# A change to a kernel

A Trainium2 kernel in raw Bass. Each change is traced through the code before it is run; then its result is given, and at the end why.

## The inputs

From the reference program:

~~~python
kernel_name = 'mk_adaln_ffn_d1_seqx_r4_145234'
_drawn_inputs = setup_inputs
def setup_inputs(seed: int=0):
    np.random.seed(seed)
    _w = jnp.asarray
    def _rec_inputs():
        import jax
        import jax.numpy as jnp
        _rk = jax.random.key(seed)
        x = -7.109e-05 + 0.9999 * jax.random.normal(jax.random.fold_in(_rk, 1), (128, 64, 1024), jnp.float32)
        _lenS = 64 - jax.random.randint(jax.random.fold_in(_rk, 7), (128,), 0, max(1, 64 // 4) + 1, jnp.int32)
        _lenS2 = 64 - jax.random.randint(jax.random.fold_in(_rk, 8), (128,), 0, max(1, 64 // 4) + 1, jnp.int32)
        itok_B_0_15 = jax.random.randint(jax.random.fold_in(_rk, 11), (128,), 0, 16, jnp.int32)
        return (x, itok_B_0_15)
    x, itok_B_0_15 = _rec_inputs()
    def _L0_cond_setup():
        import jax, jax.numpy as jnp
        import numpy as np
        NUM_CONDITIONS = 16
        IN_CH = 64
        OUT_CH = 64
        B = 64
        T = 1024
        key = jax.random.key(seed)
        k_x, k_w, k_c = jax.random.split(key, 3)
        x = jax.random.normal(k_x, (B, IN_CH, T), dtype=jnp.float32)
        bound = float(np.sqrt(6.0 / IN_CH))
        weights = jax.random.uniform(k_w, (NUM_CONDITIONS, IN_CH, OUT_CH), dtype=jnp.float32, minval=-bound, maxval=bound)
        condition = jax.random.randint(k_c, (B,), 0, NUM_CONDITIONS, dtype=jnp.int64)
        return {'x': x, 'weights': weights, 'condition': condition}
    _L0_cond_all = _L0_cond_setup()
    _L0_cond_in = {k: v for k, v in _L0_cond_all.items() if k in ('weights',)}
    del _L0_cond_all
    def _L0_ffn_setup():
        import jax, jax.numpy as jnp
        import numpy as np
        C_CLAMP = 0.5
        EPS = 1e-06
        key = jax.random.key(seed)
        ks = jax.random.split(key, 6)
        B_, S, D, O, R, E = (4, 512, 1024, 1024, 16, 8)
        x = jax.random.normal(ks[0], (B_, S, D), dtype=jnp.float32)
        W = jax.random.normal(ks[1], (O, D), dtype=jnp.float32) * (1.0 / np.sqrt(D))
        b = jax.random.normal(ks[2], (O,), dtype=jnp.float32) * 0.01
        A = jax.random.normal(ks[3], (E, D, R), dtype=jnp.float32) * (1.0 / np.sqrt(D))
        Bm = jax.random.normal(ks[4], (E, R, O), dtype=jnp.float32) * (1.0 / np.sqrt(R))
        p_scores = jax.random.uniform(ks[5], (E,), dtype=jnp.float32)
        return {'x': x, 'W': W, 'b': b, 'A': A, 'B': Bm, 'p_scores': p_scores}
    _L0_ffn_all = _L0_ffn_setup()
    _L0_ffn_in = {k: v for k, v in _L0_ffn_all.items() if k in ('W', 'b', 'A', 'B', 'p_scores')}
    del _L0_ffn_all
    return {'x': x, 'itok_B_0_15': itok_B_0_15, 'L0_cond_weights': _L0_cond_in['weights'], 'L0_ffn_W': _L0_ffn_in['W'], 'L0_ffn_b': _L0_ffn_in['b'], 'L0_ffn_A': _L0_ffn_in['A'], 'L0_ffn_B': _L0_ffn_in['B'], 'L0_ffn_p_scores': _L0_ffn_in['p_scores']}
def setup_inputs(seed=0):
    import zlib
    import numpy as np
    out = dict(_drawn_inputs(seed))
    spreads = {}
    factors = {'L0_ffn_b': 8.0}
    for name, (base, spread) in spreads.items():
        noise = np.random.default_rng([zlib.crc32(name.encode()), seed]).standard_normal(out[name].shape)
        drawn = base * np.exp(spread * noise) if base else spread * noise
        out[name] = jnp.asarray(drawn.astype(out[name].dtype))
    for name, factor in factors.items():
        out[name] = (out[name] * factor).astype(out[name].dtype)
    return out
~~~

## The kernel

This version passes the check below. Parts that the changes do not touch are left out, as marked.

~~~python
import concourse.bass as bass
from concourse import mybir
from contextlib import ExitStack
def conditioned_clamped_low_rank_linear_kernel(
    nc: bass.Bass,
    x: bass.AP,
    condition: bass.AP,
    cond_w: bass.AP,
    w: bass.AP,
    b: bass.AP,
    a: bass.AP,
    bm: bass.AP,
    p_scores: bass.AP,
    out: bass.AP,
):
    fp32 = mybir.dt.float32
    fp32r = mybir.dt.float32r
    bf16 = mybir.dt.bfloat16
    i32 = mybir.dt.int32
    ALU = mybir.AluOpType
    ACT = mybir.ActivationFunctionType
    B, C, D = x.shape
    E = cond_w.shape[1]
    _, X, R = a.shape
    P = 128
    PER = P // C
    TILES = B // PER
    PAIRS = TILES // 2
    KC = D // P
    HC = KC // 2
    H = D // 2
    XR = X * R
    WARM = 8
    STEPS = PAIRS // 2
    CLAMP, EPS = 0.5, 1e-6
    W11, W21, W22, T1, T2, T3, T4 = range(7)
    W12 = T4
    W_ORDER = (W11, W12, W21, W22)
    T_ORDER = (T4, T2, T1, T3)
    S1, S2, S3, S4 = range(4)
    S_ORDER = (S2, S3, S1, S4)
    assert (C * PER, XR, H, D % P, TILES % 4) == (P, P, 512, 0, 0) and STEPS >= 3
    x_tiles = x.rearrange("(n q) c t -> n (q c) t", q=PER)
    out_tiles = out.rearrange("(n q) c t -> n (q c) t", q=PER)
    w_blocks = {n: w[h * H:(h + 1) * H, o * H:(o + 1) * H].rearrange("(k p) o -> k p o", p=P)
                for n, h, o in ((W11, 0, 0), (W12, 0, 1), (W21, 1, 0), (W22, 1, 1))}
    ctx = ExitStack()
    with ctx:
        def sb(name, shape, dt):
            return ctx.enter_context(nc.sbuf_tensor(name, shape, dt))
        def pb(name, shape):
            return ctx.enter_context(nc.psum_tensor(name, shape, fp32))
        def sem(name):
            return ctx.enter_context(nc.semaphore(name))
        with ExitStack() as loaded:
            w_hi_raw, w_lo_raw = (loaded.enter_context(nc.sbuf_tensor(name, [P, 7, HC, H], fp32))
                                  for name in ("w_hi_raw", "w_lo_raw"))
            a_lo_raw = loaded.enter_context(nc.sbuf_tensor("a_lo_raw", [P, KC, XR], fp32))
            b_lo_raw = loaded.enter_context(nc.sbuf_tensor("b_lo_raw", [P, D], fp32))
# ... lines 60 to 65 left out
        bias = sb("bias", [P, 3, H], fp32)
        mixer = sb("mixer", [P, 2, P], fp32)
        x_in = sb("x_in", [P, 4, D], fp32)
# ... lines 69 to 76 left out
        z0 = sb("z0", [P, 2, D], fp32)
        z1 = sb("z1", [P, D], fp32)
        squares = sb("squares", [P, D], bf16)
        cond_ids = sb("cond_ids", [1, B], i32)
        stats = sb("stats", [P, 24], fp32)
        half = stats[:, 0:1]
        p_col = stats[:, 1:2]
        table_out = stats[:, 2:3]
        z11_sq, z12_sq = stats[:, 3:4], stats[:, 4:5]
        def stat(n, r):
            return stats[:, 6 + 2 * n + r:7 + 2 * n + r]
        Z_SQ, M_SQ, NORM_Z, NORM_M, TWICE_M, HALF_OVER_M, GAMMA = range(7)
        lo, up_ = slice(0, H), slice(H, D)
        idle = squares[:, lo]
        raw11 = w_hi_raw[:, T1, :, :]
# ... lines 92 to 97 left out
        b_raw = b_lo_raw[:, :]
# ... lines 99 to 102 left out
        m_ps = pb("m_ps", [P, D])
        u_ps = pb("u_ps", [P, H])
        m_last_ps = mix_ps[:, :, :].rearrange("p h n -> p (h n)")
        x_loaded = [sem(f"x_loaded{s}") for s in range(4)]
        mixer_loaded = [sem(f"mixer_loaded{r}") for r in range(2)]
        out0_stored = sem("out0_stored")
        out1_stored = sem("out1_stored")
        w_loaded = {n: [sem(f"w{name}_{k}_loaded") for k in range(HC)]
                    for n, name in ((W11, "11"), (W12, "12"), (W21, "21"), (W22, "22"))}
        ids_loaded = sem("ids_loaded")
        a_loaded = sem("a_loaded")
        bm_loaded = sem("bm_loaded")
        p_loaded = sem("p_loaded")
# ... lines 116 to 118 left out
        mixer_zeroed = sem("mixer_zeroed")
        bias_difference_ready = sem("bias_difference_ready")
# ... lines 121 to 132 left out
        bm_scaled = sem("bm_scaled")
        b_hi_ready = sem("b_hi_ready")
        b_lo_ready = sem("b_lo_ready")
        mix_done = sem("mix_done")
# ... lines 137 to 151 left out
        z12_ready = sem("z12_ready")
        z21_ready = sem("z21_ready")
        z22_ready = sem("z22_ready")
        z11_squared = sem("z11_squared")
        z12_squared = sem("z12_squared")
        z1_squared = sem("z1_squared")
        m_squared = [sem(f"m{r}_squared") for r in range(2)]
        z0_sum_ready = sem("z0_sum_ready")
        norm_z_ready = [sem(f"norm_z{r}_ready") for r in range(2)]
        norm_m_ready = [sem(f"norm_m{r}_ready") for r in range(2)]
        residual0_ready = sem("residual0_ready")
        residual1_ready = sem("residual1_ready")
# ... lines 164 to 166 left out
        m_done = [sem(f"m{r}_done") for r in range(2)]
        twice_m_ready = [sem(f"twice_m{r}_ready") for r in range(2)]
        over_m_ready = [sem(f"over_m{r}_ready") for r in range(2)]
        gamma_ready = [sem(f"gamma{r}_ready") for r in range(2)]
        out0_ready = sem("out0_ready")
        out1_ready = sem("out1_ready")
        def steps(engine, step):
            step(0, True, False)
            with engine.Fori(1, STEPS - 1) as i:
                step(i, False, False)
            step(STEPS - 1, False, True)
        def halves(t, h):
            return 2 * t + h + 1
        def s_count(p, n):
            return 4 * (p - 1) + S_ORDER.index(n) + 1
        def w_count(n, k):
            return HC * W_ORDER.index(n) + k + 1
        def t_count(n, g):
            return 2 * T_ORDER.index(n) + g + 1
        def chunks(operand, g):
            return operand[:, 2 * g:2 * g + 2, :]
        def y_part(tile, r, h):
            return tile[:, h * HC:(h + 1) * HC, r * P:(r + 1) * P]
        def mixed(h):
            return mix_ps[:, h, :].rearrange("p (k n) -> p k n", k=HC)
        def mixed_1(h):
            return m_ps[:, h * H:(h + 1) * H].rearrange("p (k n) -> p k n", k=HC)
        def first_condition(engine, t, q):
            n = t * PER + q
            return engine.value_load(condition.rearrange("(o n) -> o n", o=1)[:, n:n + 1], min_val=0, max_val=E - 1)
        def first_mixer(t, q):
            return mixer[q * C:(q + 1) * C, t, q * C:(q + 1) * C]
        def cond_block(e):
            return cond_w[:, bass.ds(e, 1), :].rearrange("c e d -> c (e d)")
        def s_raw(n):
            return {S1: s14[:, 0, :, :], S4: s14[:, 1, :, :], S2: s23[:, 0, :, :], S3: s23[:, 1, :, :]}[n]
        block = ctx.enter_context(nc.Block())
        @block.sync
        def _(sp):
            def load_mixer(t, r):
                for q in range(PER):
                    e = sp.value_load(cond_ids[0:1, bass.ds(t * PER + q, 1)], min_val=0, max_val=E - 1)
                    sp.dma_start(mixer[q * C:(q + 1) * C, r, q * C:(q + 1) * C],
                                 cond_w[:, bass.ds(e, 1), :].rearrange("c e d -> c (e d)")
                                 ).then_inc(mixer_loaded[r], 16)
            def load_w(n, chunks_of_w=range(HC)):
                for k in chunks_of_w:
                    sp.dma_start(raw[n][:, k, :], w_blocks[n][k]).then_inc(w_loaded[n][k], 16)
            sp.dma_start(x_in[:, 0, :], x_tiles[0]).then_inc(x_loaded[0], 16)
            sp.wait_ge(mixer_zeroed, 1)
            sp.dma_start(first_mixer(0, 0), cond_block(first_condition(sp, 0, 0))).then_inc(mixer_loaded[0], 16)
            sp.dma_start(x_in[:, 1, :], x_tiles[1]).then_inc(x_loaded[1], 16)
            sp.dma_start(first_mixer(1, 0), cond_block(first_condition(sp, 1, 0))).then_inc(mixer_loaded[1], 16)
            load_w(W11, (2, 3))
            load_w(W12)
            sp.dma_start(cond_ids[:, :], condition.rearrange("(o n) -> o n", o=1)).then_inc(ids_loaded, 16)
            load_w(W21)
            sp.dma_start(a_raw, a.rearrange("(k p) e r -> p k (e r)", p=P)).then_inc(a_loaded, 16)
            load_w(W22)
            sp.dma_start(p_col, p_scores.rearrange("(e o) -> e o", o=1).unsqueeze(1)
                         .to_broadcast([X, R, 1])).then_inc(p_loaded, 16)
            sp.dma_start(b_raw, bm.rearrange("e r o -> (e r) o")).then_inc(bm_loaded, 16)
            sp.dma_start(bias[:, 0:2, :], b.rearrange("(o h n) -> o h n", o=1, h=2).to_broadcast([P, 2, H])
                         ).then_inc(bias_loaded, 16)
            for r in range(2):
                sp.dma_start(x_in[:, 2 + r, :], x_tiles[2 + r]).then_inc(x_loaded[2 + r], 16)
            sp.wait_ge(ids_loaded, 16)
            for r in range(2):
                sp.wait_ge(mix_done, halves(r, 1))
                load_mixer(2 + r, r)
            def step(i, first, last):
                for j in range(2):
                    p = 2 * i + j
                    opening, closing = first and j == 0, last and j == 1
                    if opening:
                        continue
                    if not closing:
                        sp.wait_ge(residual1_ready, p)
                        sp.dma_start(x_in[:, 2 * (1 - j) + 1, :], x_tiles[2 * p + 3]
                                     ).then_inc(x_loaded[2 * (1 - j) + 1], 16)
                        sp.wait_ge(mix_done, halves(2 * p + 1, 1))
                        load_mixer(2 * p + 3, 1)
                    sp.wait_ge(out1_ready, p)
                    sp.dma_start(out_tiles[2 * p - 1], z1[:, :]).then_inc(out1_stored, 16)
                    if not closing:
                        sp.wait_ge(residual0_ready, 2 * p)
                        sp.dma_start(x_in[:, 2 * (1 - j), :], x_tiles[2 * p + 2]
                                     ).then_inc(x_loaded[2 * (1 - j)], 16)
                        load_mixer(2 * p + 2, 0)
                    sp.wait_ge(out0_ready, p)
                    sp.dma_start(out_tiles[2 * p - 2], z0[:, 1 - j, :]).then_inc(out0_stored, 16)
            steps(sp, step)
            sp.wait_ge(out1_ready, PAIRS)
            sp.dma_start(out_tiles[TILES - 1], z1[:, :]).then_inc(out1_stored, 16)
            for h, c in enumerate((lo, up_)):
                sp.wait_ge(out0_ready, PAIRS + h)
                sp.dma_start(out_tiles[TILES - 2][:, c], z0[:, 1, c]).then_inc(out0_stored, 16)
            sp.wait_ge(out0_stored, 16 * (PAIRS + 1))
            sp.wait_ge(out1_stored, 16 * PAIRS)
        @block.gpsimd
        def _(pool):
            def make_s1(p):
                pool.wait_ge(s2_made, p)
                nc.gpsimd.tensor_tensor(s14[:, 0, :, :], s23[:, 0, :, :], s14[:, 0, :, :], ALU.add).then_inc(s1_made, 1)
            def make_s4(p):
                pool.wait_ge(s2_made, p)
                nc.gpsimd.tensor_tensor(s14[:, 1, :, :], s14[:, 1, :, :], s23[:, 0, :, :],
                                        ALU.subtract).then_inc(s4_made, 1)
            def residual1(p, slot):
                pool.wait_ge(z1_squared, p + 1)
                nc.gpsimd.tensor_tensor(z1[:, :], z1[:, :], x_in[:, slot, :], ALU.add).then_inc(residual1_ready, 1)
            def residual0(p, par, h):
                cols = slice(h * H, (h + 1) * H)
                pool.wait_ge(z12_squared if h else z11_squared, p + 1)
                nc.gpsimd.tensor_tensor(z0[:, par, cols], z0[:, par, cols], x_in[:, 2 * par, cols],
                                        ALU.add).then_inc(residual0_ready, 1)
            def norm_z0(p):
                pool.wait_ge(z11_squared, p + 1)
                pool.wait_ge(z12_squared, p + 1)
                nc.gpsimd.tensor_tensor(stat(Z_SQ, 0), z11_sq, z12_sq, ALU.add).then_inc(z0_sum_ready, 1)
                pool.wait_ge(z0_sum_ready, p + 1)
                nc.gpsimd.tensor_tensor(stat(NORM_Z, 0), stat(Z_SQ, 0), half, ALU.pow).then_inc(norm_z_ready[0], 1)
            def norm_z1(p):
                pool.wait_ge(z1_squared, p + 1)
                nc.gpsimd.tensor_tensor(stat(NORM_Z, 1), stat(Z_SQ, 1), half, ALU.pow).then_inc(norm_z_ready[1], 1)
            def norm_m(p, r):
                pool.wait_ge(m_squared[r], p + 1)
                nc.gpsimd.tensor_tensor(stat(NORM_M, r), stat(M_SQ, r), half, ALU.pow).then_inc(norm_m_ready[r], 1)
            nc.gpsimd.memset(squares[:, :], 0.0).then_inc(idle_set, 1)
            nc.gpsimd.memset(half, 0.5).then_inc(half_set, 1)
            pool.wait_ge(half_set, 1)
            def step(i, first, last):
                for j in range(2):
                    p = 2 * i + j
                    opening = first and j == 0
                    if first and j == 1:
                        norm_z1(0)
                        norm_m(0, 1)
                        norm_z0(0)
                    elif not opening:
                        norm_z1(p - 1)
                        residual1(p - 1, 2 * (1 - j) + 1)
                        norm_m(p - 1, 1)
                        make_s1(p)
                        norm_z0(p - 1)
                        residual0(p - 1, 1 - j, 1)
                        make_s4(p)
                    if not opening:
                        residual0(p, j, 0)
                        norm_m(p - 1, 0)
            steps(pool, step)
            norm_z1(PAIRS - 1)
            norm_m(PAIRS - 1, 1)
            norm_m(PAIRS - 1, 0)
            norm_z0(PAIRS - 1)
        @block.scalar
        def _(act):
            def split_w(n, chunks_of_w=range(HC)):
                for k in chunks_of_w:
                    act.wait_ge(w_loaded[n][k], 16)
                    nc.scalar.copy(w_hi[:, n, k, :], raw[n][:, k, :]).then_inc(w_hi_ready, 1)
            def split_t(n, g):
                act.wait_ge({T1: t1_made, T2: t2_made, T3: t3_made, T4: t4_made}[n], g + 1)
                if n == T4:
                    act.wait_ge(plain_done, 4)
                elif n == T1:
                    act.wait_ge(w_lo_ready, w_count(W11, HC - 1))
                elif n == T3:
                    act.wait_ge(t_lo_ready, t_count(T4, g))
                nc.scalar.copy(chunks(w_hi[:, n, :, :], g), chunks(raw_t[n], g)).then_inc(t_hi_ready, 1)
            def split_y(t, r, h, source=mixed):
                act.wait_ge(mix_done, halves(t, h))
                nc.scalar.copy(y_part(y_hi, r, h), source(h)).then_inc(y_hi_ready, 1)
            def copy_y(p, h, first):
                if not first:
                    act.wait_ge(s_lo_ready, s_count(p - 1, S4 if h else S1))
                nc.scalar.copy(s14[:, h, :, :], mixed(h)).then_inc(y_copied, 1)
            def split_s(p, n, first=False):
                act.wait_ge({S1: s1_made, S2: s2_made, S3: s3_made, S4: s4_made}[n], p)
                if not first:
                    act.wait_ge(p_done[{S1: 5, S2: 6, S3: 7, S4: 3}[n]], p - 1)
                nc.scalar.copy(s_hi[:, n, :, :], s_raw(n)).then_inc(s_hi_ready, 1)
            def split_u(p, first):
                act.wait_ge(u_done, p + 1)
                if not first:
                    act.wait_ge(m_done[0], p)
                nc.scalar.copy(u_hi[:, :], u_ps[:, 0:2 * P]).then_inc(u_hi_ready, 1)
            def square_z11(p, par, opening):
                act.wait_ge(z11_ready, p + 1)
                if not opening:
                    act.wait_ge(z12_squared, p)
                    act.wait_ge(z0_sum_ready, p)
                nc.scalar.activation(squares[:, lo], z0[:, par, lo], ACT.Square,
                                     accum_out=z11_sq).then_inc(z11_squared, 1)
            def square_z12(p, par, before):
                act.wait_ge(z12_ready, p + 1)
                act.wait_ge(before, p + 1)
                nc.scalar.activation(squares[:, lo], z0[:, par, up_], ACT.Square,
                                     accum_out=z12_sq).then_inc(z12_squared, 1)
            def square_z1(p, opening):
                act.wait_ge(z21_ready, p + 1)
                act.wait_ge(z22_ready, p + 1)
                if opening:
                    act.wait_ge(z11_squared, 1)
                else:
                    act.wait_ge(m_squared[0], p)
                    act.wait_ge(norm_z_ready[1], p)
                nc.scalar.activation(squares[:, :], z1[:, :], ACT.Square,
                                     accum_out=stat(Z_SQ, 1)).then_inc(z1_squared, 1)
            def square_m1(p, opening):
                act.wait_ge(m_done[1], p + 1)
                act.wait_ge(z1_squared, p + 1)
                if not opening:
                    act.wait_ge(norm_m_ready[1], p)
                nc.scalar.activation(squares[:, :], m_ps[:, :], ACT.Square,
                                     accum_out=stat(M_SQ, 1)).then_inc(m_squared[1], 1)
            def square_m0(p, first, after_z11=True):
                act.wait_ge(m_done[0], p + 1)
                if after_z11:
                    act.wait_ge(z11_squared, p + 2)
                else:
                    act.wait_ge(m_squared[1], p + 1)
                if not first:
                    act.wait_ge(norm_m_ready[0], p)
                nc.scalar.activation(squares[:, :], (m_ps[:, :] if after_z11 else m_last_ps), ACT.Square,
                                     accum_out=stat(M_SQ, 0)).then_inc(m_squared[0], 1)
            act.wait_ge(mixer_zeroed, 1)
            act.dma_start(first_mixer(0, 1), cond_block(first_condition(act, 0, 1))).then_inc(mixer_loaded[0], 16)
            for k in range(2):
                act.dma_start(raw11[:, k, :], w_blocks[W11][k]).then_inc(w_loaded[W11][k], 16)
            act.dma_start(first_mixer(1, 1), cond_block(first_condition(act, 1, 1))).then_inc(mixer_loaded[1], 16)
            act.wait_ge(half_set, 1)
            nc.scalar.activation(table_out, half, ACT.Square).then_inc(table_loaded, 1)
            split_y(0, 0, 0)
            split_w(W11, (0,))
            split_y(0, 0, 1)
            split_w(W11, (1, 2, 3))
            for h in range(2):
                split_y(1, 1, h, mixed_1)
            split_w(W12)
            split_w(W21)
            act.wait_ge(a_loaded, 16)
            nc.scalar.copy(a_hi[:, :, :], a_raw).then_inc(a_hi_ready, 1)
            split_w(W22)
            act.wait_ge(bm_scaled, 1)
            nc.scalar.copy(b_hi[:, :], b_raw).then_inc(b_hi_ready, 1)
            square_z11(0, 0, True)
            split_u(0, True)
            for h in range(2):
                split_y(2, 0, h)
                copy_y(1, h, True)
            split_t(T4, 0)
            split_t(T4, 1)
            split_t(T2, 0)
            for h in range(2):
                split_y(3, 1, h)
            split_t(T2, 1)
            square_z1(0, True)
            square_m1(0, True)
            square_z12(0, 0, m_squared[1])
            split_s(1, S2, True)
            split_t(T1, 0)
            split_t(T1, 1)
            split_s(1, S3, True)
            split_t(T3, 0)
            split_t(T3, 1)
            split_s(1, S1, True)
            def step(i, first, last):
                for j in range(2):
# ... lines 436 to 449 left out
                    if not closing:
                        for h in range(2):
                            split_y(2 * p + 2, 0, h)
                            copy_y(p + 1, h, False)
                        for h in range(2):
                            split_y(2 * p + 3, 1, h)
                    square_z1(p, False)
                    square_m1(p, False)
            steps(act, step)
            square_m0(PAIRS - 1, False, False)
            square_z12(PAIRS - 1, 1, m_squared[0])
        @block.vector
        def _(dve):
            def split_w(n, chunks_of_w=range(HC)):
                for k in chunks_of_w:
                    dve.wait_ge(w_hi_ready, w_count(n, k))
                    nc.vector.tensor_tensor(w_lo[:, n, k, :], raw[n][:, k, :], w_hi[:, n, k, :].bitcast(fp32),
                                            ALU.subtract).then_inc(w_lo_ready, 1)
            def make_t3(g):
                nc.vector.tensor_tensor(chunks(raw_t[T3], g), chunks(raw22, g), chunks(raw12, g), ALU.subtract
                                        ).then_inc(t3_made, 1)
            def make_t1(g):
                dve.wait_ge(t3_made, g + 1)
                dve.wait_ge(w_lo_ready, w_count(W12, 2 * g + 1))
                nc.vector.tensor_tensor(chunks(raw_t[T1], g), chunks(raw12, g), chunks(raw11, g), ALU.subtract
                                        ).then_inc(t1_made, 1)
            def make_t2(g):
                dve.wait_ge(t1_made, g + 1)
                dve.wait_ge(w_lo_ready, w_count(W22, 2 * g + 1))
                nc.vector.tensor_tensor(chunks(raw_t[T2], g), chunks(raw22, g), chunks(raw_t[T1], g), ALU.subtract
                                        ).then_inc(t2_made, 1)
            def make_t4(g):
                dve.wait_ge(t2_made, g + 1)
                dve.wait_ge(w_lo_ready, w_count(W21, 2 * g + 1))
                nc.vector.tensor_tensor(chunks(raw_t[T4], g), chunks(raw21, g), chunks(raw_t[T2], g), ALU.subtract
                                        ).then_inc(t4_made, 1)
            def split_t(n, g):
                dve.wait_ge(t_hi_ready, t_count(n, g))
                if n == T2:
                    dve.wait_ge(t4_made, g + 1)
                elif n == T1:
                    dve.wait_ge(t2_made, g + 1)
                nc.vector.tensor_tensor(chunks(w_lo[:, n, :, :], g), chunks(raw_t[n], g),
                                        chunks(w_hi[:, n, :, :], g).bitcast(fp32), ALU.subtract
                                        ).then_inc(t_lo_ready, 1)
            def split_y(p, r, h, opening=False, source=mixed):
                dve.wait_ge(y_hi_ready, halves(2 * p + r, h))
                if r == 0 and not opening:
                    dve.wait_ge(y_copied, 2 * p + h - 1)
                nc.vector.tensor_tensor(y_part(y_lo, r, h), source(h), y_part(y_hi, r, h).bitcast(fp32),
                                        ALU.subtract).then_inc(y_lo_ready, 1)
            def make_s3(p, first):
                dve.wait_ge(y_copied, 2 * p - 1)
                if not first:
                    dve.wait_ge(s_lo_ready, s_count(p - 1, S3))
                nc.vector.tensor_tensor(s23[:, 1, :, :], s14[:, 0, :, :], mixed(0), ALU.subtract).then_inc(s3_made, 1)
            def make_s2(p, first):
                dve.wait_ge(s3_made, p)
                if not first:
                    dve.wait_ge(s1_made, p - 1)
                    dve.wait_ge(s4_made, p - 1)
                nc.vector.tensor_tensor(s23[:, 0, :, :], mixed(1), s23[:, 1, :, :], ALU.subtract).then_inc(s2_made, 1)
            def split_s(p, n):
                dve.wait_ge(s_hi_ready, s_count(p, n))
                nc.vector.tensor_tensor(s_lo[:, n, :, :], s_raw(n), s_hi[:, n, :, :].bitcast(fp32),
                                        ALU.subtract).then_inc(s_lo_ready, 1)
            def split_u(p):
                dve.wait_ge(u_hi_ready, p + 1)
                nc.vector.tensor_tensor(u_lo[:, :], u_ps[:, 0:2 * P], u_hi[:, :].bitcast(fp32),
                                        ALU.subtract).then_inc(u_lo_ready, 1)
            def make_gamma(p, r):
                dve.wait_ge(norm_m_ready[r], p + 1)
                nc.vector.tensor_scalar(stat(TWICE_M, r), stat(NORM_M, r), EPS, 1.0 / CLAMP, ALU.add,
                                        ALU.mult).then_inc(twice_m_ready[r], 1)
                dve.wait_ge(twice_m_ready[r], p + 1)
                nc.vector.reciprocal(stat(HALF_OVER_M, r), stat(TWICE_M, r)).then_inc(over_m_ready[r], 1)
                dve.wait_ge(norm_z_ready[r], p + 1)
                dve.wait_ge(over_m_ready[r], p + 1)
                nc.vector.tensor_scalar(stat(GAMMA, r), stat(NORM_Z, r), stat(HALF_OVER_M, r), 1.0, ALU.mult,
                                        ALU.min).then_inc(gamma_ready[r], 1)
            def add_m0(p, par):
                dve.wait_ge(gamma_ready[0], p + 1)
                dve.wait_ge(residual0_ready, 2 * p + 2)
                nc.vector.scalar_tensor_tensor(out=z0[:, par, :], in0=m_ps[:, :], scalar=stat(GAMMA, 0), in1=z0[:, par, :],
                                               op0=ALU.mult, op1=ALU.add).then_inc(out0_ready, 1)
            def add_m1(p):
                dve.wait_ge(gamma_ready[1], p + 1)
                dve.wait_ge(residual1_ready, p + 1)
                nc.vector.scalar_tensor_tensor(out=z1[:, :], in0=m_ps[:, :], scalar=stat(GAMMA, 1), in1=z1[:, :],
                                               op0=ALU.mult, op1=ALU.add).then_inc(out1_ready, 1)
            def make_u2(p, par):
                dve.wait_ge(p_done[6], p)
                dve.wait_ge(p1_biased, p)
                nc.vector.tensor_tensor(z0[:, par, up_], b_ps[:, :], z0[:, par, up_], ALU.add).then_inc(u2_ready, 1)
            def make_u3(p, par):
                dve.wait_ge(p_done[7], p)
                dve.wait_ge(u2_ready, p)
                nc.vector.tensor_tensor(z1[:, up_], b_ps[:, :], z0[:, par, up_], ALU.add).then_inc(u3_ready, 1)
            def make_z11(p, par):
                dve.wait_ge(p_done[2], p)
                nc.vector.tensor_tensor(z0[:, par, lo], b_ps[:, :], bias[:, 0, :], ALU.add).then_inc(z11_ready, 1)
            def make_z12(p, par):
                dve.wait_ge(p_done[3], p)
                nc.vector.tensor_tensor(z0[:, par, up_], c_ps[:, :], z0[:, par, up_], ALU.add).then_inc(z12_ready, 1)
            def make_z22(p):
                dve.wait_ge(p_done[5], p)
                nc.vector.tensor_tensor(z1[:, up_], c_ps[:, :], z1[:, up_], ALU.add).then_inc(z22_ready, 1)
            def add_p4_bias(p):
                dve.wait_ge(p_done[4], p)
                dve.wait_ge(out1_stored, 16 * p)
                nc.vector.tensor_tensor(z1[:, lo], a_ps[:, :], bias[:, 2, :], ALU.add).then_inc(p4_biased, 1)
            def bias_p1(p, par):
                dve.wait_ge(p_done[1], p)
                nc.vector.tensor_tensor(z0[:, par, up_], b_ps[:, :], bias[:, 1, :], ALU.add).then_inc(p1_biased, 1)
            nc.vector.memset(mixer[:, :, :], 0.0).then_inc(mixer_zeroed, 1)
            split_y(0, 0, 0, True)
            split_w(W11, (0,))
# ... lines 567 to 569 left out
                split_y(0, 1, h, True, mixed_1)
            split_w(W12)
            split_w(W21)
            dve.wait_ge(a_hi_ready, 1)
            nc.vector.tensor_tensor(a_lo[:, :, :], a_raw, a_hi[:, :, :].bitcast(fp32), ALU.subtract).then_inc(a_lo_ready, 1)
            split_w(W22)
            dve.wait_ge(bm_loaded, 16)
            dve.wait_ge(p_loaded, 16)
            nc.vector.tensor_scalar(b_raw, b_raw, p_col, None, ALU.mult).then_inc(bm_scaled, 1)
            make_t3(0)
            make_t3(1)
            dve.wait_ge(bias_loaded, 16)
            dve.wait_ge(plain_done, 5)
            nc.vector.tensor_tensor(z0[:, 0, lo], b_ps[:, :], bias[:, 0, :], ALU.add).then_inc(z11_ready, 1)
            dve.wait_ge(b_hi_ready, 1)
            nc.vector.tensor_tensor(b_lo[:, :], b_raw, b_hi[:, :].bitcast(fp32), ALU.subtract).then_inc(b_lo_ready, 1)
            make_t1(0)
            make_t1(1)
            dve.wait_ge(plain_done, 6)
            nc.vector.tensor_tensor(z1[:, lo], a_ps[:, :], bias[:, 0, :], ALU.add).then_inc(z21_ready, 1)
            make_t2(0)
            make_t2(1)
            split_u(0)
            dve.wait_ge(plain_done, 7)
            nc.vector.tensor_tensor(z0[:, 0, up_], c_ps[:, :], bias[:, 1, :], ALU.add).then_inc(z12_ready, 1)
            make_t4(0)
            for h in range(2):
                split_y(1, 0, h)
            make_t4(1)
            dve.wait_ge(plain_done, 8)
            nc.vector.tensor_tensor(z1[:, up_], m_ps[:, lo], bias[:, 1, :], ALU.add).then_inc(z22_ready, 1)
            split_t(T4, 0)
            split_t(T4, 1)
            split_y(1, 1, 0)
            make_s3(1, True)
            split_y(1, 1, 1)
            make_s2(1, True)
            split_t(T2, 0)
            bias_p1(1, 1)
            dve.wait_ge(z1_squared, 1)
            nc.vector.tensor_tensor(z1[:, :], z1[:, :], x_in[:, 1, :], ALU.add).then_inc(residual1_ready, 1)
            make_gamma(0, 1)
            add_m1(0)
            split_t(T2, 1)
            split_s(1, S2)
            dve.wait_ge(s2_made, 1)
            nc.vector.tensor_tensor(s14[:, 0, :, :], s23[:, 0, :, :], s14[:, 0, :, :], ALU.add).then_inc(s1_made, 1)
            split_t(T1, 0)
            make_z11(1, 1)
            split_t(T1, 1)
            nc.vector.tensor_tensor(bias[:, 2, :], bias[:, 0, :], bias[:, 1, :], ALU.subtract
                                    ).then_inc(bias_difference_ready, 1)
            split_s(1, S3)
            split_s(1, S1)
            nc.vector.tensor_tensor(s14[:, 1, :, :], s14[:, 1, :, :], s23[:, 0, :, :], ALU.subtract).then_inc(s4_made, 1)
            split_t(T3, 0)
            dve.wait_ge(bias_difference_ready, 1)
            add_p4_bias(1)
            dve.wait_ge(z12_squared, 1)
            nc.vector.tensor_tensor(z0[:, 0, :], z0[:, 0, :], x_in[:, 0, :], ALU.add).then_inc(residual0_ready, 2)
            split_t(T3, 1)
            make_u2(1, 1)
            split_s(1, S4)
            def step(i, first, last):
                for j in range(2):
                    p = 2 * i + j
# ... lines 636 to 638 left out
                    if not first:
# ... lines 640 to 642 left out
                        add_m1(p - 1)
                        dve.wait_ge(out0_stored, 16 * (p - 1))
                        bias_p1(p, j)
                        for n in (S3, S1, S4):
# ... lines 647 to 659 left out
                    dve.wait_ge(u3_ready, p)
                    nc.vector.tensor_tensor(z1[:, lo], z1[:, lo], z1[:, up_], ALU.add).then_inc(z21_ready, 1)
                    dve.wait_ge(z21_ready, p + 1)
                    make_z22(p)
                    if not closing:
                        split_y(p + 1, 1, 0)
                        make_s3(p + 1, False)
                        split_y(p + 1, 1, 1)
                        make_s2(p + 1, False)
            steps(dve, step)
            dve.wait_ge(z1_squared, PAIRS)
            nc.vector.tensor_tensor(z1[:, :], z1[:, :], x_in[:, 3, :], ALU.add).then_inc(residual1_ready, 1)
            make_z12(PAIRS - 1, 1)
            make_gamma(PAIRS - 1, 1)
            add_m1(PAIRS - 1)
            dve.wait_ge(z12_squared, PAIRS)
            nc.vector.tensor_tensor(z0[:, 1, up_], z0[:, 1, up_], x_in[:, 2, up_], ALU.add).then_inc(residual0_ready, 1)
            make_gamma(PAIRS - 1, 0)
            dve.wait_ge(gamma_ready[0], PAIRS)
            dve.wait_ge(residual0_ready, 2 * PAIRS)
            for c in (lo, up_):
                nc.vector.scalar_tensor_tensor(out=z0[:, 1, c], in0=m_last_ps[:, c], scalar=stat(GAMMA, 0),
                                               in1=z0[:, 1, c], op0=ALU.mult, op1=ALU.add).then_inc(out0_ready, 1)
        @block.tensor
        def _(pe):
            def mix(r, slot, h, source=mixed):
                for k in range(HC):
                    made = nc.tensor.matmul(source(h)[:, k, :],
                                            x_in[:, slot, (h * HC + k) * P:(h * HC + k + 1) * P],
                                            mixer[:, r, :], start=True, stop=True)
                made.then_inc(mix_done, 1)
            def product(bank, hi, lo_, n, start=True, stop=True, w_arrives=False, group_open=False):
                for k in range(HC):
                    if w_arrives:
# ... lines 694 to 701 left out
                return summed
            def product_y(bank, r, h, n, start=True):
                return product(bank[:, :], y_part(y_hi, r, h), y_part(y_lo, r, h), n, start)
            def product_s(bank, s, n, start=True):
                return product(bank[:, :], s_hi[:, s, :, :], s_lo[:, s, :, :], n, start)
            def plain(bank, r, h, n):
                product(bank, y_part(y_hi, r, h), y_part(y_lo, r, h), n, h == 0, h == 1, r == 0, True
                        ).then_inc(plain_done, 1)
            def y_ready(t, h):
                pe.wait_ge(y_hi_ready, halves(t, h))
                pe.wait_ge(y_lo_ready, halves(t, h))
            def s_ready(p, n):
                pe.wait_ge(s_hi_ready, s_count(p, n))
                pe.wait_ge(s_lo_ready, s_count(p, n))
            def u_ready(p):
                pe.wait_ge(u_hi_ready, p + 1)
                pe.wait_ge(u_lo_ready, p + 1)
            def down():
                for k in range(KC):
                    passes = [(a_hi, y_hi), (a_hi, y_lo), (a_lo, y_hi)]
                    for n, (left, right) in enumerate(passes):
                        summed = nc.tensor.matmul(u_ps[:, 0:2 * P], left[:, k, :], right[:, k, :],
                                                  start=(k == 0 and n == 0), stop=(k == KC - 1 and n == 2))
                summed.then_inc(u_done, 1)
            def up(r, m):
                part = slice(r * P, (r + 1) * P)
                passes = [(u_hi, b_hi), (u_hi, b_lo), (u_lo, b_hi)]
                for n, (left, right) in enumerate(passes):
                    for h in range(2):
                        c = slice(h * H, (h + 1) * H)
                        summed = nc.tensor.matmul(m[:, c], left[:, part], right[:, c], start=(n == 0), stop=(n == 2))
                summed.then_inc(m_done[r], 1)
            def mix_next_0(i, j, p):
                pe.wait_ge(x_loaded[2 * (1 - j)], 16 * (i + j + 1))
                pe.wait_ge(mixer_loaded[0], 16 * PER * (p + 2))
                pe.wait_ge(s3_made, p)
                mix(0, 2 * (1 - j), 0)
                pe.wait_ge(s2_made, p)
                mix(0, 2 * (1 - j), 1)
            def mix_next_1(i, j, p):
                pe.wait_ge(x_loaded[2 * (1 - j) + 1], 16 * (i + j + 1))
                pe.wait_ge(mixer_loaded[1], 16 * PER * (p + 2))
                for h in range(2):
                    pe.wait_ge(y_lo_ready, halves(2 * p + 2, h))
                    mix(1, 2 * (1 - j) + 1, h)
# ... lines 747 to 837 left out
_INS = ['x', 'itok_B_0_15', 'L0_cond_weights', 'L0_ffn_W', 'L0_ffn_b', 'L0_ffn_A', 'L0_ffn_B', 'L0_ffn_p_scores']
def kernel(**inputs):
# ... lines 840 to 849 left out
    for name in _INS:
        a = _np.ascontiguousarray(laid_out[name])
        arrays[f"in_{name}_dram"] = a
        args.append(nc.dram_tensor(f"in_{name}_dram", a.shape, _mybir.dt.from_np(a.dtype), kind="ExternalInput").ap())
    shape = inputs['x'].shape
    args.append(nc.dram_tensor("out_0_dram", shape, _mybir.dt.float32, kind="ExternalOutput").ap())
# ... lines 856 to 859 left out
~~~

## The check

Each version is built for the chip and then run in the instruction-level simulator with its race detector on. The run must end, and the outputs must be finite and agree with the reference within bounds. A version can fail by a data race, a semaphore race, a deadlock, NaN or inf, wrong values, a read of memory that it has not written, or a refusal by the build. The simulator fills memory that was never written with NaN and refuses most reads of bytes that still belong to an earlier tile.

## Change 1, to the kernel above

~~~diff
--- before.py
+++ after.py
@@ -193,7 +193,7 @@
             return m_ps[:, h * H:(h + 1) * H].rearrange("p (k n) -> p k n", k=HC)
         def first_condition(engine, t, q):
             n = t * PER + q
-            return engine.value_load(condition.rearrange("(o n) -> o n", o=1)[:, n:n + 1], min_val=0, max_val=E - 1)
+            return engine.value_load(cond_ids[0:1, n:n + 1], min_val=0, max_val=E - 1)
         def first_mixer(t, q):
             return mixer[q * C:(q + 1) * C, t, q * C:(q + 1) * C]
         def cond_block(e):
@@ -212,14 +212,15 @@
             def load_w(n, chunks_of_w=range(HC)):
                 for k in chunks_of_w:
                     sp.dma_start(raw[n][:, k, :], w_blocks[n][k]).then_inc(w_loaded[n][k], 16)
+            sp.dma_start(cond_ids[:, :], condition.rearrange("(o n) -> o n", o=1)).then_inc(ids_loaded, 16)
             sp.dma_start(x_in[:, 0, :], x_tiles[0]).then_inc(x_loaded[0], 16)
             sp.wait_ge(mixer_zeroed, 1)
+            sp.wait_ge(ids_loaded, 16)
             sp.dma_start(first_mixer(0, 0), cond_block(first_condition(sp, 0, 0))).then_inc(mixer_loaded[0], 16)
             sp.dma_start(x_in[:, 1, :], x_tiles[1]).then_inc(x_loaded[1], 16)
             sp.dma_start(first_mixer(1, 0), cond_block(first_condition(sp, 1, 0))).then_inc(mixer_loaded[1], 16)
             load_w(W11, (2, 3))
             load_w(W12)
-            sp.dma_start(cond_ids[:, :], condition.rearrange("(o n) -> o n", o=1)).then_inc(ids_loaded, 16)
             load_w(W21)
             sp.dma_start(a_raw, a.rearrange("(k p) e r -> p k (e r)", p=P)).then_inc(a_loaded, 16)
             load_w(W22)
@@ -240,6 +241,11 @@
                     opening, closing = first and j == 0, last and j == 1
                     if opening:
                         continue
+                    if first:
+                        sp.wait_ge(residual0_ready, 2)
+                        sp.dma_start(x_in[:, 0, :], x_tiles[4]).then_inc(x_loaded[0], 16)
+                        sp.wait_ge(mix_done, halves(2, 1))
+                        load_mixer(4, 0)
                     if not closing:
                         sp.wait_ge(residual1_ready, p)
                         sp.dma_start(x_in[:, 2 * (1 - j) + 1, :], x_tiles[2 * p + 3]
@@ -248,7 +254,7 @@
                         load_mixer(2 * p + 3, 1)
                     sp.wait_ge(out1_ready, p)
                     sp.dma_start(out_tiles[2 * p - 1], z1[:, :]).then_inc(out1_stored, 16)
-                    if not closing:
+                    if not first and not closing:
                         sp.wait_ge(residual0_ready, 2 * p)
                         sp.dma_start(x_in[:, 2 * (1 - j), :], x_tiles[2 * p + 2]
                                      ).then_inc(x_loaded[2 * (1 - j)], 16)
@@ -256,13 +262,13 @@
                     sp.wait_ge(out0_ready, p)
                     sp.dma_start(out_tiles[2 * p - 2], z0[:, 1 - j, :]).then_inc(out0_stored, 16)
             steps(sp, step)
-            sp.wait_ge(out1_ready, PAIRS)
-            sp.dma_start(out_tiles[TILES - 1], z1[:, :]).then_inc(out1_stored, 16)
             for h, c in enumerate((lo, up_)):
-                sp.wait_ge(out0_ready, PAIRS + h)
-                sp.dma_start(out_tiles[TILES - 2][:, c], z0[:, 1, c]).then_inc(out0_stored, 16)
+                sp.wait_ge(out1_ready, PAIRS + h)
+                sp.dma_start(out_tiles[TILES - 1][:, c], z1[:, c]).then_inc(out1_stored, 16)
+            sp.wait_ge(out0_ready, PAIRS)
+            sp.dma_start(out_tiles[TILES - 2][:, lo], z0[:, 1, lo]).then_inc(out0_stored, 16)
             sp.wait_ge(out0_stored, 16 * (PAIRS + 1))
-            sp.wait_ge(out1_stored, 16 * PAIRS)
+            sp.wait_ge(out1_stored, 16 * (PAIRS + 1))
         @block.gpsimd
         def _(pool):
             def make_s1(p):
@@ -315,8 +321,8 @@
                         residual0(p, j, 0)
                         norm_m(p - 1, 0)
             steps(pool, step)
+            norm_m(PAIRS - 1, 1)
             norm_z1(PAIRS - 1)
-            norm_m(PAIRS - 1, 1)
             norm_m(PAIRS - 1, 0)
             norm_z0(PAIRS - 1)
         @block.scalar
@@ -355,6 +361,7 @@
                 act.wait_ge(z11_ready, p + 1)
                 if not opening:
                     act.wait_ge(z12_squared, p)
+                    act.wait_ge(m_squared[1], p)
                     act.wait_ge(z0_sum_ready, p)
                 nc.scalar.activation(squares[:, lo], z0[:, par, lo], ACT.Square,
                                      accum_out=z11_sq).then_inc(z11_squared, 1)
@@ -367,7 +374,7 @@
                 act.wait_ge(z21_ready, p + 1)
                 act.wait_ge(z22_ready, p + 1)
                 if opening:
-                    act.wait_ge(z11_squared, 1)
+                    act.wait_ge(z12_squared, 1)
                 else:
                     act.wait_ge(m_squared[0], p)
                     act.wait_ge(norm_z_ready[1], p)
@@ -380,23 +387,21 @@
                     act.wait_ge(norm_m_ready[1], p)
                 nc.scalar.activation(squares[:, :], m_ps[:, :], ACT.Square,
                                      accum_out=stat(M_SQ, 1)).then_inc(m_squared[1], 1)
-            def square_m0(p, first, after_z11=True):
+            def square_m0(p, first):
                 act.wait_ge(m_done[0], p + 1)
-                if after_z11:
-                    act.wait_ge(z11_squared, p + 2)
-                else:
-                    act.wait_ge(m_squared[1], p + 1)
+                act.wait_ge(z11_squared, p + 2)
                 if not first:
                     act.wait_ge(norm_m_ready[0], p)
-                nc.scalar.activation(squares[:, :], (m_ps[:, :] if after_z11 else m_last_ps), ACT.Square,
+                nc.scalar.activation(squares[:, :], m_ps[:, :], ACT.Square,
                                      accum_out=stat(M_SQ, 0)).then_inc(m_squared[0], 1)
-            act.wait_ge(mixer_zeroed, 1)
-            act.dma_start(first_mixer(0, 1), cond_block(first_condition(act, 0, 1))).then_inc(mixer_loaded[0], 16)
-            for k in range(2):
-                act.dma_start(raw11[:, k, :], w_blocks[W11][k]).then_inc(w_loaded[W11][k], 16)
-            act.dma_start(first_mixer(1, 1), cond_block(first_condition(act, 1, 1))).then_inc(mixer_loaded[1], 16)
+            act.dma_start(raw11[:, 0, :], w_blocks[W11][0]).then_inc(w_loaded[W11][0], 16)
             act.wait_ge(half_set, 1)
             nc.scalar.activation(table_out, half, ACT.Square).then_inc(table_loaded, 1)
+            act.wait_ge(mixer_zeroed, 1)
+            act.wait_ge(ids_loaded, 16)
+            act.dma_start(first_mixer(0, 1), cond_block(first_condition(act, 0, 1))).then_inc(mixer_loaded[0], 16)
+            act.dma_start(raw11[:, 1, :], w_blocks[W11][1]).then_inc(w_loaded[W11][1], 16)
+            act.dma_start(first_mixer(1, 1), cond_block(first_condition(act, 1, 1))).then_inc(mixer_loaded[1], 16)
             split_y(0, 0, 0)
             split_w(W11, (0,))
             split_y(0, 0, 1)
@@ -408,6 +413,9 @@
             act.wait_ge(a_loaded, 16)
             nc.scalar.copy(a_hi[:, :, :], a_raw).then_inc(a_hi_ready, 1)
             split_w(W22)
+            act.wait_ge(bm_loaded, 16)
+            act.wait_ge(p_loaded, 16)
+            nc.scalar.activation(b_raw, b_raw, ACT.Copy, scale=p_col).then_inc(bm_scaled, 1)
             act.wait_ge(bm_scaled, 1)
             nc.scalar.copy(b_hi[:, :], b_raw).then_inc(b_hi_ready, 1)
             square_z11(0, 0, True)
@@ -415,6 +423,7 @@
             for h in range(2):
                 split_y(2, 0, h)
                 copy_y(1, h, True)
+            square_z12(0, 0, z11_squared)
             split_t(T4, 0)
             split_t(T4, 1)
             split_t(T2, 0)
@@ -423,7 +432,6 @@
             split_t(T2, 1)
             square_z1(0, True)
             square_m1(0, True)
-            square_z12(0, 0, m_squared[1])
             split_s(1, S2, True)
             split_t(T1, 0)
             split_t(T1, 1)
@@ -453,11 +461,29 @@
                             copy_y(p + 1, h, False)
                         for h in range(2):
                             split_y(2 * p + 3, 1, h)
-                    square_z1(p, False)
-                    square_m1(p, False)
+                    if not closing:
+                        square_z1(p, False)
+                        square_m1(p, False)
             steps(act, step)
-            square_m0(PAIRS - 1, False, False)
+            act.wait_ge(m_done[1], PAIRS)
+            act.wait_ge(m_squared[0], PAIRS - 1)
+            act.wait_ge(norm_m_ready[1], PAIRS - 1)
+            nc.scalar.activation(squares[:, :], m_ps[:, :], ACT.Square,
+                                 accum_out=stat(M_SQ, 1)).then_inc(m_squared[1], 1)
+            act.wait_ge(z21_ready, PAIRS)
+            act.wait_ge(z22_ready, PAIRS)
+            act.wait_ge(m_squared[1], PAIRS)
+            act.wait_ge(norm_z_ready[1], PAIRS - 1)
+            nc.scalar.activation(squares[:, :], z1[:, :], ACT.Square,
+                                 accum_out=stat(Z_SQ, 1)).then_inc(z1_squared, 1)
+            act.wait_ge(m_done[0], PAIRS)
+            act.wait_ge(z1_squared, PAIRS)
+            act.wait_ge(norm_m_ready[0], PAIRS - 1)
+            nc.scalar.activation(squares[:, :], m_last_ps, ACT.Square,
+                                 accum_out=stat(M_SQ, 0)).then_inc(m_squared[0], 1)
             square_z12(PAIRS - 1, 1, m_squared[0])
+            act.wait_ge(out0_ready, PAIRS + 1)
+            act.dma_start(out_tiles[TILES - 2][:, up_], z0[:, 1, up_]).then_inc(out0_stored, 16)
         @block.vector
         def _(dve):
             def split_w(n, chunks_of_w=range(HC)):
@@ -573,9 +599,6 @@
             dve.wait_ge(a_hi_ready, 1)
             nc.vector.tensor_tensor(a_lo[:, :, :], a_raw, a_hi[:, :, :].bitcast(fp32), ALU.subtract).then_inc(a_lo_ready, 1)
             split_w(W22)
-            dve.wait_ge(bm_loaded, 16)
-            dve.wait_ge(p_loaded, 16)
-            nc.vector.tensor_scalar(b_raw, b_raw, p_col, None, ALU.mult).then_inc(bm_scaled, 1)
             make_t3(0)
             make_t3(1)
             dve.wait_ge(bias_loaded, 16)
@@ -585,6 +608,8 @@
             nc.vector.tensor_tensor(b_lo[:, :], b_raw, b_hi[:, :].bitcast(fp32), ALU.subtract).then_inc(b_lo_ready, 1)
             make_t1(0)
             make_t1(1)
+            nc.vector.tensor_tensor(bias[:, 2, :], bias[:, 0, :], bias[:, 1, :], ALU.subtract
+                                    ).then_inc(bias_difference_ready, 1)
             dve.wait_ge(plain_done, 6)
             nc.vector.tensor_tensor(z1[:, lo], a_ps[:, :], bias[:, 0, :], ALU.add).then_inc(z21_ready, 1)
             make_t2(0)
@@ -598,6 +623,9 @@
             make_t4(1)
             dve.wait_ge(plain_done, 8)
             nc.vector.tensor_tensor(z1[:, up_], m_ps[:, lo], bias[:, 1, :], ALU.add).then_inc(z22_ready, 1)
+            dve.wait_ge(z11_squared, 1)
+            dve.wait_ge(z12_squared, 1)
+            nc.vector.tensor_tensor(z0[:, 0, :], z0[:, 0, :], x_in[:, 0, :], ALU.add).then_inc(residual0_ready, 2)
             split_t(T4, 0)
             split_t(T4, 1)
             split_y(1, 1, 0)
@@ -617,16 +645,12 @@
             split_t(T1, 0)
             make_z11(1, 1)
             split_t(T1, 1)
-            nc.vector.tensor_tensor(bias[:, 2, :], bias[:, 0, :], bias[:, 1, :], ALU.subtract
-                                    ).then_inc(bias_difference_ready, 1)
             split_s(1, S3)
             split_s(1, S1)
             nc.vector.tensor_tensor(s14[:, 1, :, :], s14[:, 1, :, :], s23[:, 0, :, :], ALU.subtract).then_inc(s4_made, 1)
             split_t(T3, 0)
             dve.wait_ge(bias_difference_ready, 1)
             add_p4_bias(1)
-            dve.wait_ge(z12_squared, 1)
-            nc.vector.tensor_tensor(z0[:, 0, :], z0[:, 0, :], x_in[:, 0, :], ALU.add).then_inc(residual0_ready, 2)
             split_t(T3, 1)
             make_u2(1, 1)
             split_s(1, S4)
@@ -667,19 +691,27 @@
                         split_y(p + 1, 1, 1)
                         make_s2(p + 1, False)
             steps(dve, step)
+            dve.wait_ge(z21_ready, PAIRS)
+            dve.wait_ge(z22_ready, PAIRS)
+            nc.vector.tensor_tensor(x_in[:, 3, :], z1[:, :], x_in[:, 3, :], ALU.add).then_inc(residual1_ready, 1)
+            make_gamma(PAIRS - 1, 1)
+            def close_1(c):
+                nc.vector.scalar_tensor_tensor(out=z1[:, c], in0=m_ps[:, c], scalar=stat(GAMMA, 1), in1=x_in[:, 3, c],
+                                               op0=ALU.mult, op1=ALU.add).then_inc(out1_ready, 1)
             dve.wait_ge(z1_squared, PAIRS)
-            nc.vector.tensor_tensor(z1[:, :], z1[:, :], x_in[:, 3, :], ALU.add).then_inc(residual1_ready, 1)
+            dve.wait_ge(gamma_ready[1], PAIRS)
+            dve.wait_ge(residual1_ready, PAIRS)
+            close_1(lo)
             make_z12(PAIRS - 1, 1)
-            make_gamma(PAIRS - 1, 1)
-            add_m1(PAIRS - 1)
-            dve.wait_ge(z12_squared, PAIRS)
-            nc.vector.tensor_tensor(z0[:, 1, up_], z0[:, 1, up_], x_in[:, 2, up_], ALU.add).then_inc(residual0_ready, 1)
+            close_1(up_)
+            dve.wait_ge(z12_ready, PAIRS)
+            nc.vector.tensor_tensor(x_in[:, 2, up_], z0[:, 1, up_], x_in[:, 2, up_], ALU.add).then_inc(residual0_ready, 1)
             make_gamma(PAIRS - 1, 0)
             dve.wait_ge(gamma_ready[0], PAIRS)
             dve.wait_ge(residual0_ready, 2 * PAIRS)
-            for c in (lo, up_):
-                nc.vector.scalar_tensor_tensor(out=z0[:, 1, c], in0=m_last_ps[:, c], scalar=stat(GAMMA, 0),
-                                               in1=z0[:, 1, c], op0=ALU.mult, op1=ALU.add).then_inc(out0_ready, 1)
+            for c, x_sum in ((lo, z0[:, 1, lo]), (up_, x_in[:, 2, up_])):
+                nc.vector.scalar_tensor_tensor(out=z0[:, 1, c], in0=m_last_ps[:, c], scalar=stat(GAMMA, 0), in1=x_sum,
+                                               op0=ALU.mult, op1=ALU.add).then_inc(out0_ready, 1)
         @block.tensor
         def _(pe):
             def mix(r, slot, h, source=mixed):
~~~

### Trace

1. Hunks in order.
 - `first_condition` reads `cond_ids` (SBUF) instead of DRAM.
 - sp loads `cond_ids` first and waits `ids_loaded`.
 - sp opening step: tile 4 into `x_in[:,0]` and mixer 0 earlier; the `not closing` branch is narrowed.
 - sp tail: `z1` stored in halves, `z0` lo only, new counts.
 - Pool tail: `norm_m` before `norm_z1`.
 - ACT: `square_z11` gains `m_squared[1]`; opening `square_z1` waits `z12_squared`; `square_m0` loses a parameter; opening DMAs reordered; `b_raw` scaled on ACT; `square_z12(0)` earlier; closing order m1, z1, m0, z12, then a store.
 - DVE: `b_raw` scaling removed, `bias[:,2]` and the pair-0 residual earlier, a new closing sequence writing `x_in[:,3]` and `x_in[:,2,up_]`.

2. `cond_ids`: who writes before the first read? The sp DMA adds 16 to `ids_loaded`; sp and ACT each do `wait_ge(ids_loaded, 16)` before `value_load`. It is the only DMA on that semaphore, so 16 means landed, as the Trainium skill's DMA page requires. `mixer_zeroed` still precedes both engines' mixer writes. The early `raw11` chunk 0 load needs no mixer. ACT waits on `half_set` (Pool) and `mixer_zeroed` (DVE), both raised without any ACT input.

3. sp opening step, i=0: j=0 continues; j=1 gives p=1. It waits `residual0_ready >= 2`, loads tile 4 in slot 0, waits `mix_done >= halves(2,1)` = 6, then loads mixer 0. Could slot 0 still be read? The residual count of 2 comes from the DVE add that reads slot 0; tile 0's mix finished before z existed. Pool's first `residual0(1,1,0)` adds only 1, and its next increment needs `z12_squared` 2, so a value of 2 includes the DVE's +2. Mixer 0 was last read by tile 2, whose second half is `mix_done` 6. PE's later wait is `x_loaded[0]` 16*(0+1+1)=32, consistent with one earlier load. `not first` suppresses exactly the duplicate. For p=2 the old branch loads slot 2, tile 6, after `residual0_ready` 4 and `mix_done` for tile 5, hence tile 4 too. No double or missing load.

4. Does the earlier pair-0 residual create a cycle? DVE waits `z11_squared` 1 and `z12_squared` 1 after z22. ACT reaches `square_z12(0,0,z11_squared)` after `copy_y(1,1)`. That needs `z12_ready` 1, incremented by DVE before `make_t4(0)`. The ACT operations ahead need `u_done` and `mix_done` 5 and 6; DVE's own `split_y(1,0,h)` before the residual already needed those mixes and copies. ACT's `split_t(T4,0)` comes afterwards and needs `t4_made`, already made. No cycle in printed lines. The z0 writes are complete because ACT waited for both ready semaphores before squaring.

5. `squares` writers: opening order z11(0), z12(0), z1(0), m1(0). The waits are `z11_squared` 1, `z12_squared` 1, `z1_squared` 1. z11(1) formerly inherited m1(0) through z12(0). Is that link lost? The new `wait_ge(m_squared[1], p)` with p=1 restores it. Middle p: z11(p) waits m1(p-1), m0(p-1) waits `z11_squared` p+1, and z1(p) waits `m_squared[0]` p. The calls inside the loop (lines 436 to 449) are left out. `norm_z0(0)` on Pool follows z1(0) and m1(0), neither of which needs it.

6. `bm_scaled`: ACT waits `bm_loaded` and `p_loaded`, then an in-place Copy with `scale=p_col`, a [P,1] fp32 pointer; the ScalarE page allows pointer scale, computed as an fp32 FMA, so a product with zero bias rounds like the multiply. `bm_scaled` 1 precedes the b_hi read. DVE makes `b_lo` after `b_hi_ready`, so after scaling. The two waits leaving DVE guarded only `b_raw`/`p_col`. sp's two loads wait on nothing after the mixer opening, so ACT cannot block them.

7. `bias[:,2]` now follows the `bias_loaded` wait, and `add_p4_bias(1)` still waits `bias_difference_ready`. Closes.

8. Closing ACT. In the last step j=1 is closing, so z1 and m1 are skipped exactly once; the printed code supplies them. m1 waits `m_done[1]` PAIRS, `m_squared[0]` PAIRS-1 (hence z11(PAIRS-1)) and `norm_m_ready[1]` PAIRS-1, protecting the old M_SQ. z1 waits m1 and `norm_z_ready[1]` PAIRS-1. m0 waits z1 and `norm_m_ready[0]` PAIRS-1. Pool order is norm_m 1, norm_z 1, norm_m 0, norm_z0, matching. `z1_squared` now depends on `m_done[1]`; the PE waits before the last `up` are partly left out. DVE's `make_z12` now needs gamma 1 beforehand; the printed `up` and DVE lines show no need for z12 before m1, and nothing is inferred about the unseen ones.

9. Closing DVE. `x_in[:,3]` is overwritten after `z21_ready` and `z22_ready` PAIRS. Is the mix read of slot 3 finished? z depends on products of y, which ACT copied only after `mix_done`; DVE had also waited `y_hi_ready`. Pool's last residual1 is pair PAIRS-2, slot 1, a different slot. DVE waited `residual1_ready` PAIRS-1 inside `add_m1(PAIRS-2)`, so its own increment makes PAIRS and cannot stand in for Pool's. ACT and DVE both only read z1 meanwhile; `close_1` overwrites z1 after `z1_squared` PAIRS. It also waits gamma and `residual1_ready`, covering the same-engine read-after-write that the VectorE page says DRAIN does not cover.

10. `m_ps` in `close_1` is read after gamma 1, so after ACT's m1 square. ACT's concurrent m0 square uses `mix_ps`, other banks; z1 and z12 squares are SBUF. No collision.

11. `x_in[:,2,up_]` is written after `z12_ready` PAIRS; Pool's residual0(PAIRS-1,1,0) uses only lo. Count: 2 + (PAIRS-1) + (PAIRS-2) + 1 = 2*PAIRS, the value waited. The final write of `z0[:,1,up_]` could overlap ACT's square read; gamma 0 needs `norm_z_ready[0]`, which needs `z12_squared` PAIRS. Closed. `m_last_ps` is read after norm_m 0.

12. Stores. `out1_ready`: PAIRS-1 plus two halves, so waits PAIRS and PAIRS+1 name lo and up. `out1_stored`: PAIRS-1 full plus two, 16*(PAIRS+1). `out0_ready` PAIRS is lo, PAIRS+1 is up, awaited by ACT. `out0_stored` totals 16*(PAIRS+1); that final wait needs both engines' stores. Earlier DVE waits reach only 16*(PAIRS-2), before these stores exist.

13. No fault follows. The riskiest access is the in-place reuse of `x_in[:,3]` and the z1 overwrite, closed by `dve.wait_ge(z22_ready, PAIRS)` and `dve.wait_ge(z1_squared, PAIRS)`, with the `residual1_ready` wait of step 9. The residual risk is a hidden PE wait around the last `up`. The forecast is a pass.

Verdict before the run: it passes the check (chance of passing: 88 in 100).

### Result

The version passed the check. It also gave the right result on a Trainium2 chip.

## Why change 1 passed

A near version failed with a data race:

~~~text
RaceCondition: Single-core race (core 0)
WRITE(mixer) without proper synchronization with prior op WRITE(mixer) which is DVE instruction #1, but this WRITE is only synchronized with DVE instructions through #0. The current op is SDMA packets on HWDGE queue of Activation (qActDynamicHW) engines 0,1,2,3,4,5,6,7,8,9,10,11,12,13,14,15 (#0 on engine 0).
Prior Instruction I-1111 : DVE Memset out=[dt.float32@mixer_set:[[256, 128], [1, 256]]] mode=Const constant=0  update:S[mixer_zeroed]++1
[cut]
~~~

From that version to this one (the hunks that bear on the fault; 15 others are left out):

~~~diff
--- before.py
+++ after.py
@@ -388,10 +395,12 @@
                 nc.scalar.activation(squares[:, :], m_ps[:, :], ACT.Square,
                                      accum_out=stat(M_SQ, 0)).then_inc(m_squared[0], 1)
-            act.dma_start(first_mixer(0, 1), cond_block(first_condition(act, 0, 1))).then_inc(mixer_loaded[0], 16)
-            for k in range(2):
-                act.dma_start(raw11[:, k, :], w_blocks[W11][k]).then_inc(w_loaded[W11][k], 16)
-            act.dma_start(first_mixer(1, 1), cond_block(first_condition(act, 1, 1))).then_inc(mixer_loaded[1], 16)
+            act.dma_start(raw11[:, 0, :], w_blocks[W11][0]).then_inc(w_loaded[W11][0], 16)
             act.wait_ge(half_set, 1)
             nc.scalar.activation(table_out, half, ACT.Square).then_inc(table_loaded, 1)
+            act.wait_ge(mixer_zeroed, 1)
+            act.wait_ge(ids_loaded, 16)
+            act.dma_start(first_mixer(0, 1), cond_block(first_condition(act, 0, 1))).then_inc(mixer_loaded[0], 16)
+            act.dma_start(raw11[:, 1, :], w_blocks[W11][1]).then_inc(w_loaded[W11][1], 16)
+            act.dma_start(first_mixer(1, 1), cond_block(first_condition(act, 1, 1))).then_inc(mixer_loaded[1], 16)
             split_y(0, 0, 0)
             split_w(W11, (0,))
~~~

Start-up is where the order could most easily break. DVE zeroes the whole `mixer` with `nc.vector.memset(mixer[:, :, :], 0.0).then_inc(mixer_zeroed, 1)`, while ACT's queue writes two blocks of it. In this version `act.wait_ge(mixer_zeroed, 1)` stands before both ACT `first_mixer` DMAs. sp has its own wait, which does not order ACT. `act.wait_ge(ids_loaded, 16)` likewise puts the DMA into `cond_ids` before ACT's `value_load`.

The near version issued `act.dma_start(first_mixer(0, 1), ...)` with no `mixer_zeroed` wait on ACT. Its message names a DMA on `qActDynamicHW` writing `mixer` and the prior DVE Memset I-1111, which updates `mixer_zeroed`. A late memset could erase the loaded block (not run on a chip). The message does not say which of ACT's two mixer DMAs it is; the first is likely. The other changed lines between the versions do not order this pair.

The rule comes from the message and from the Trainium skill's overview: engines run independently and are ordered only through semaphores. The kernel before the change held the same wait; this change moves it below the first `raw11` load and the table activation but keeps it before the mixer writes.

The trace in hindsight. The forecast was right. Step 2 decided the place that the near version broke: it records that `mixer_zeroed` "still precedes both engines' mixer writes". The recounts hold: `mix_done` 6 for tile 2, `residual0_ready` 2*PAIRS, `out1_ready` and `out0_ready` PAIRS+1, and both final stores 16*(PAIRS+1). Step 13 ranked the closing reuse of `x_in[:,3]` and `z1` as riskiest; the lines it quotes close it together with the `residual1_ready` wait of step 9. Steps 5 and 8 rested partly on left-out lines, the calls inside ACT's loop and PE's waits before the last `up`. The pass settles both doubts for the simulator, and the correct chip result shows that the run finished there.

To carry over. When start-up DMAs into a buffer that another engine zeroes are reordered or shared between two issuing queues, check that each issuing engine is itself ordered after the memset before its first write, for example by a wait on the memset's semaphore or on a signal sent after such a wait.
